# A change to a kernel

A Trainium2 kernel in raw Bass. Each change is traced through the code before it is run; then its result is given, and at the end why.

## The inputs

From the reference program:

~~~python
kernel_name = 'mk_dlrm_tower_d1_rec_r8_f91a1b'
~~~

The reference program's inputs, by name, type and shape:

~~~text
dense_ctx: float32 [2048, 16]
ids: int32 [2048, 39]
tbl_0: float32 [1000, 16]
tbl_1: float32 [1000, 16]
tbl_2: float32 [125000, 16]
tbl_3: float32 [12500, 16]
tbl_4: float32 [12500, 16]
tbl_5: float32 [1000, 16]
tbl_6: float32 [125000, 16]
tbl_7: float32 [12500, 16]
tbl_8: float32 [125000, 16]
tbl_9: float32 [12500, 16]
tbl_10: float32 [1000, 16]
tbl_11: float32 [1250, 16]
tbl_12: float32 [125000, 16]
tbl_13: float32 [125000, 16]
tbl_14: float32 [1000, 16]
tbl_15: float32 [12500, 16]
tbl_16: float32 [125000, 16]
tbl_17: float32 [1000, 16]
tbl_18: float32 [1250, 16]
tbl_19: float32 [1250, 16]
tbl_20: float32 [125000, 16]
tbl_21: float32 [125000, 16]
tbl_22: float32 [12500, 16]
tbl_23: float32 [12500, 16]
tbl_24: float32 [1000, 16]
tbl_25: float32 [1000, 16]
tbl_26: float32 [125000, 16]
tbl_27: float32 [1250, 16]
tbl_28: float32 [125000, 16]
tbl_29: float32 [125000, 16]
tbl_30: float32 [12500, 16]
tbl_31: float32 [12500, 16]
tbl_32: float32 [1000, 16]
tbl_33: float32 [125000, 16]
tbl_34: float32 [1000, 16]
tbl_35: float32 [125000, 16]
tbl_36: float32 [12500, 16]
tbl_37: float32 [1000, 16]
tbl_38: float32 [12500, 16]
W_top1: float32 [272, 512]
b_top1: float32 [512]
W_top2: float32 [512, 256]
b_top2: float32 [256]
W_top3: float32 [256, 1]
L0_rec_W0: float32 [128, 1521]
L0_rec_W1: float32 [128, 4992]
~~~

## The kernel

This version passes the check below.

~~~python
import numpy as np
import concourse.bass as bass
from concourse import mybir
from contextlib import ExitStack
F = 39
D = 16
B = 2048
H = 128
KT = (F + 1) // 2
ROWS = F
CYCLE = F
FO = F + 1
TB = 128
TILES = B // TB
CB = 32
COLS = CB * D
CPT = TB // CB
CHUNKS = B // CB
HALF = 2 * COLS
HALVES = CHUNKS // 2
Q = COLS // 128
QB = CB // Q
ET = 4
DPB = D // ET
H1, H2 = 512, 256
M1, M2 = H1 // 128, H2 // 128
GAP = 32
E_SLOTS = 2
RG = 4
KR = 128 // RG
RB = QB // RG
HB = TB // 2
VOCAB, VK = 1000, 8
VP = VOCAB // VK
SETS = (((0, 5, 10), (1,)), ((14, 24, 34),), ((17, 25), (32, 37)))
LOOKED = tuple(f for parts in SETS for part in parts for f in part)
GATHERED = tuple(f for f in range(F) if f not in LOOKED)
NS = len(LOOKED)
SET_FIRST = tuple(sum(len(p) for q in SETS[:n] for p in q) for n in range(len(SETS) + 1))
SET_MAX = max(SET_FIRST[n + 1] - SET_FIRST[n] for n in range(len(SETS)))
STARTS = ((0, 0, 0), (1, 2, 3), (6, 12, 7), (31, 23, 22))
MIXED = (0, 13)
BASES = STARTS + (MIXED,)
PAIRS = ((0, 1), (0, 2), (0, 3), (0, 4), (1, 2), (1, 3), (2, 3))
NT = len(PAIRS)
R = 3 * F
LOOK_AT = (2, 3, 0)
E_AT = ((1, 1), (1, 2), (1, 3), (2, 0))
GROUPS = ((0, 1, 2, 0), (0, 3, 2, 2), (1, 2, 2, 4), (2, 3, 1, 6))
NG = len(GROUPS)
NATIVE = 3
LOADS = sum(map(len, BASES))
LAYER1 = ((5, 5, 3, 3), (0, 0, 0, 2), (1, 3, 1, 1), (4, 4, 3, 4))
def after(engine, semaphore, value):
    if value > 0:
        engine.wait_ge(semaphore, value)
def tile_rows(k):
    return len(BASES[PAIRS[k][1]]) * F
def in_parts(n):
    _, _, count, first = GROUPS[n]
    return range(first, first + count - (first + count - 1 == NATIVE))
def layer1_step(c, p):
    order = [(n, m) for n in (1, 2, 3, 0) for m in range(4)]
    first = 0
    for n, m in order:
        if (n, m) == (c, p):
            return range(first, first + LAYER1[c][p])
        first += LAYER1[n][m]
def weight_runs():
    for k, (a, b) in enumerate(PAIRS):
        for n in range(len(BASES[b])):
            shift = (BASES[b][n] - BASES[a][n]) % F
            start = BASES[a][n]
            if shift >= KT:
                shift, start = F - shift, BASES[b][n]
            yield n * F, k, start, shift, F - start
            if start:
                yield n * F + F - start, k, 0, shift, start
def cin_tower(nc, dense_t, ids, tables, w_top1, b_top1, w_top2, b_top2, w_top3, w0, w1,
              select, identity, e_scratch, out):
    f32, f32r, i32, bf16 = mybir.dt.float32, mybir.dt.float32r, mybir.dt.int32, mybir.dt.bfloat16
    ALU = mybir.AluOpType
    ACT = mybir.ActivationFunctionType
    rows_scratch = e_scratch.rearrange("b d x -> (b d x)")[0:B * D * FO].rearrange("(b d f) -> b d f", d=D, f=FO)
    runs = list(weight_runs())
    ctx = ExitStack()
    with ctx:
        def sb(name, shape, dt=f32):
            return ctx.enter_context(nc.sbuf_tensor(name, shape, dt))
        def ps(name, shape, dt=f32):
            return ctx.enter_context(nc.psum_tensor(name, shape, dt))
        def sem(name):
            return ctx.enter_context(nc.semaphore(name))
        ident = sb("ident", [128, 128])
        w0_hi = sb("w0_hi", [R, NT, H], f32r)
        w0_lo = sb("w0_lo", [R, NT, H], f32r)
        w0_native = sb("w0_native", [R, H])
        w1T = sb("w1T", [H, F, H])
        wt1_cin = sb("wt1_cin", [128, 2, H1])
        wt1_dense = sb("wt1_dense", [3 * GAP, H1], f32r)
        wt2 = sb("wt2", [128, M1, H2])
        wt3 = sb("wt3", [128, M2])
        bias1 = sb("bias1", [128, M1])
        bias2 = sb("bias2", [128, M2])
        dense_now = sb("dense_now", [3 * GAP, TB])
        dense_parts = sb("dense_parts", [3 * GAP, TB], f32r)
        row_number = sb("row_number", [128, 1])
        k_number = sb("k_number", [128, VK])
        numbers_i = sb("numbers_i", [128, 1 + VK], i32)
        id_row = sb("id_row", [128, TILES, NS])
        id_turned = sb("id_turned", [128, 2, TB], bf16)
        id_spread = sb("id_spread", [VP, NS, TB], bf16)
        id_k = sb("id_k", [128, NS, TILES])
        tab = sb("tab", [VP, NS, VK * D])
        one_hot = [sb(f"one_hot{n}", [VP, SET_MAX, TB]) for n in range(2)]
        k_mask = sb("k_mask", [128, NS, VK])
        masked = sb("masked", [128, SET_MAX, VK, D])
        ids_sb = sb("ids_sb", [128, TILES, F], i32)
        e_rows = [sb(f"e_rows{n}", [128, F * D]) for n in range(E_SLOTS)]
        e_d = sb("e_d", [128, D, 2 * F + 1])
        eT = sb("eT", [2 * F, TB, D])
        bases = [sb(f"bases{n}", [R, len(BASES), HALF]) for n in range(2)]
        products = sb("products", [R, NT, COLS])
        product_hi = sb("product_hi", [R, NT, COLS], f32r)
        product_lo = sb("product_lo", [R, NT, COLS], f32r)
        x1 = sb("x1", [H, COLS])
        x1T = sb("x1T", [128, Q, H])
        e_diag = [sb(f"e_diag{n}", [128, RB, Q, FO]) for n in range(2)]
        G = sb("G", [H, FO, 2 * TB])
        z2 = sb("z2", [H, TB])
        h1 = sb("h1", [128, M1, TB])
        h2 = sb("h2", [128, M2, TB])
        y = id_turned[0:1, :, :].rearrange("p n b -> p (n b)").bitcast(f32)
        id_scratch = nc.dram_tensor("id_scratch", (TILES, NS, TB), bf16, kind="Internal").ap()
        staging = G[:, :, :].rearrange("p f b -> p (f b)")
        w0_both = staging[0:R, 0:2 * NT * H].rearrange("p (a k h) -> p a k h", a=2, k=NT)
        w0_sum = w0_both[:, 0, :, :]
        wt1_dense_f = staging[0:3 * GAP, 2 * NT * H:2 * NT * H + H1]
        id_part = staging[:, 2 * NT * H + H1:2 * NT * H + H1 + 2 * NS * TILES].bitcast(i32).rearrange("p (a t s) -> p a t s", a=2, s=NS)
        x1_ps = ps("x1_ps", [H, COLS])
        x1T_ps = ps("x1T_ps", [128, COLS])
        aux_ps = ps("aux_ps", [128, COLS])
        g_ps = [ps(f"g_ps{n}", [128, Q, RB, FO]) for n in range(RG)]
        z2_ps = ps("z2_ps", [128, TB])
        mlp_ps = x1T_ps[:, :].rearrange("p (m b) -> p m b", b=TB)
        ident_loaded = sem("ident_loaded")
        ids_loaded = [sem(f"ids_loaded{n}") for n in range(2)]
        zeroed = sem("zeroed")
        w0_loaded = sem("w0_loaded")
        w0_step = sem("w0_step")
        w0_split = sem("w0_split")
        w1_loaded = sem("w1_loaded")
        wt1_dense_loaded = sem("wt1_dense_loaded")
        wt1_dense_split = sem("wt1_dense_split")
        tab_loaded = sem("tab_loaded")
        numbers_made = sem("numbers_made")
        id_parts_made = sem("id_parts_made")
        lookup_ready = sem("lookup_ready")
        id_turned_in_ps = sem("id_turned_in_ps")
        id_turned_ready = sem("id_turned_ready")
        id_stored = sem("id_stored")
        id_spread_ready = sem("id_spread_ready")
        one_hot_ready = sem("one_hot_ready")
        k_mask_ready = sem("k_mask_ready")
        looked_in_ps = sem("looked_in_ps")
        masked_ready = sem("masked_ready")
        looked_up = sem("looked_up")
        dense_loaded = sem("dense_loaded")
        dense_hi_ready = sem("dense_hi_ready")
        dense_split = sem("dense_split")
        mlp_loaded = sem("mlp_loaded")
        gathered = [sem(f"gathered{n}") for n in range(E_SLOTS)]
        e_d_ready = sem("e_d_ready")
        e_stored = sem("e_stored")
        eT_in_ps = sem("eT_in_ps")
        eT_ready = sem("eT_ready")
        bases_ready = [sem(f"bases_ready{n}") for n in range(2)]
        product_ready = sem("product_ready")
        hi_ready = sem("hi_ready")
        lo_ready = sem("lo_ready")
        contracted = sem("contracted")
        x1_ready = sem("x1_ready")
        x1T_in_ps = sem("x1T_in_ps")
        x1T_ready = sem("x1T_ready")
        e_diag_ready = [sem(f"e_diag_ready{n}") for n in range(2)]
        e_diag_zeroed = sem("e_diag_zeroed")
        g_in_ps = sem("g_in_ps")
        g_ready = sem("g_ready")
        z2_in_ps = sem("z2_in_ps")
        z2_ready = sem("z2_ready")
        h1_in_ps = sem("h1_in_ps")
        h1_ready = sem("h1_ready")
        h2_in_ps = sem("h2_in_ps")
        h2_ready = sem("h2_ready")
        y_in_ps = sem("y_in_ps")
        y_ready = sem("y_ready")
        y_stored = sem("y_stored")
        block = ctx.enter_context(nc.Block())
        @block.sync
        def _(sp):
            def store_e(t):
                sp.wait_ge(e_d_ready, t + 1)
                sp.dma_start(rows_scratch[t * TB:(t + 1) * TB, :, :], e_d[:, :, F:2 * F + 1]).then_inc(e_stored, 16)
            def load_bases(u):
                sp.wait_ge(eT_ready, u // 2 * ET + (u % 2 + 1) * (ET // 2))
                after(sp, product_ready, (u - 1) * 2 * NG)
                half = eT[:, :, :].rearrange("r b d -> r (b d)")[:, u % 2 * HALF:(u % 2 + 1) * HALF]
                for a, starts in enumerate(BASES):
                    for n, start in enumerate(starts):
                        sp.dma_start(bases[u % 2][n * F:(n + 1) * F, a, :],
                                     half[start:start + F, :]).then_inc(bases_ready[u % 2], 16)
            def spread(g):
                sp.wait_ge(e_stored, (g // CPT + 1) * 16)
                sp.wait_ge(e_diag_zeroed, 2)
                after(sp, g_in_ps, RG * (g - 1))
                rows = rows_scratch[g * CB:(g + 1) * CB, :, :].rearrange("(r q n) d f -> r n d q f", r=RG, n=RB)
                for r in range(RG):
                    for n in range(RB):
                        sp.dma_start(e_diag[g % 2][r * KR + n * D:r * KR + (n + 1) * D, n, :, :],
                                     rows[r, n]).then_inc(e_diag_ready[g % 2], 16)
            def spread_ids(t):
                sp.wait_ge(id_stored, 32)
                after(sp, one_hot_ready, t * len(SETS))
                sp.dma_start(id_spread[:, :, :], id_scratch[t:t + 1, :, :].to_broadcast([VP, NS, TB])).then_inc(id_spread_ready, 16)
            def load_dense(t):
                after(sp, dense_split, t)
                for n in range(3 * GAP // D):
                    sp.dma_start(dense_now[n * D:(n + 1) * D, :], dense_t[:, t * TB:(t + 1) * TB]).then_inc(dense_loaded, 16)
            def store_y(t):
                sp.wait_ge(y_ready, t + 1)
                sp.dma_start(out.rearrange("b o -> o b")[:, t * TB:(t + 1) * TB], y).then_inc(y_stored, 16)
            tile_ids = ids.rearrange("(t b) f -> b t f", b=TB)
            sp.dma_start(ids_sb[:, 0:1, :], tile_ids[:, 0:1, :]).then_inc(ids_loaded[0], 16)
            sp.dma_start(ids_sb[:, 1:TILES, :], tile_ids[:, 1:TILES, :]).then_inc(ids_loaded[1], 16)
            sp.dma_start(ident[:, :], identity).then_inc(ident_loaded, 16)
            for n, f in enumerate(LOOKED):
                sp.dma_start(tab[:, n, :], tables[f].rearrange("(p k) d -> p (k d)", k=VK)).then_inc(tab_loaded, 16)
            sp.wait_ge(zeroed, 1)
            for n in range(3):
                sp.dma_start(wt1_dense_f[n * GAP:n * GAP + D, :], w_top1[2 * H:2 * H + D, :]).then_inc(wt1_dense_loaded, 16)
            sp.dma_start(w1T[:, :, :], w1).then_inc(w1_loaded, 16)
            sp.dma_start(wt1_cin[:, :, :], w_top1[0:2 * H, :].rearrange("(k p) n -> p k n", p=128)).then_inc(mlp_loaded, 16)
            sp.dma_start(wt2[:, :, :], w_top2.rearrange("(k p) n -> p k n", p=128)).then_inc(mlp_loaded, 16)
            sp.dma_start(wt3[:, :], w_top3).then_inc(mlp_loaded, 16)
            sp.dma_start(bias1[:, :], b_top1).then_inc(mlp_loaded, 16)
            sp.dma_start(bias2[:, :], b_top2).then_inc(mlp_loaded, 16)
            sp.wait_ge(id_turned_ready, 2)
            rows_of_ids = id_scratch.rearrange("t s b -> (t s) b")
            sp.dma_start(rows_of_ids[0:128, :], id_turned[:, 0, :]).then_inc(id_stored, 16)
            sp.dma_start(rows_of_ids[128:TILES * NS, :], id_turned[0:TILES * NS - 128, 1, :]).then_inc(id_stored, 16)
            spread_ids(0)
            spread_ids(1)
            store_e(0)
            sp.wait_ge(zeroed, 3)
            load_bases(0)
            for g in range(CHUNKS):
                t, c = divmod(g, CPT)
                if g % 2 == 0 and g // 2 + 1 < HALVES:
                    load_bases(g // 2 + 1)
                spread(g)
                if c == 1 and t + 1 < TILES:
                    store_e(t + 1)
                if c == 0 and t >= 3:
                    store_y(t - 3)
                if c == 1 and t >= 1:
                    load_dense(t - 1)
                if c == 1 and t + 2 < TILES:
                    spread_ids(t + 2)
            store_y(TILES - 3)
            load_dense(TILES - 1)
            store_y(TILES - 2)
            store_y(TILES - 1)
            sp.wait_ge(y_stored, 16 * TILES)
        @block.gpsimd
        def _(pool):
            nc.gpsimd.iota(numbers_i[:, 0:1], pattern=[[0, 1]], base=0, channel_multiplier=1).then_inc(numbers_made, 1)
            nc.gpsimd.iota(numbers_i[:, 1:1 + VK], pattern=[[1, VK]], base=0, channel_multiplier=0).then_inc(numbers_made, 1)
            for t in range(TILES):
                if t <= 1:
                    pool.wait_ge(ids_loaded[t], 16)
                after(pool, e_d_ready, t - E_SLOTS + 1)
                for f in GATHERED:
                    nc.gpsimd.indirect_dma_start(
                        out=e_rows[t % E_SLOTS][:, f * D:(f + 1) * D], out_offset=None, in_=tables[f],
                        in_offset=bass.IndirectOffsetOnAxis(ap=ids_sb[:, t, f:f + 1], axis=0),
                    ).then_inc(gathered[t % E_SLOTS], 16)
        @block.tensor
        def _(pe):
            def look_up(t, n):
                pe.wait_ge(one_hot_ready, t * len(SETS) + n + 1)
                after(pe, masked_ready, t * len(SETS) + n)
                if n == 0:
                    after(pe, eT_ready, t * ET)
                for m, s in enumerate(range(SET_FIRST[n], SET_FIRST[n + 1])):
                    last = nc.tensor.matmul(aux_ps[:, m * TB:(m + 1) * TB], one_hot[(t * len(SETS) + n) % 2][:, m, :], tab[:, s, :], start=True, stop=True)
                last.then_inc(looked_in_ps, 1)
            def transpose_e(t, n):
                pe.wait_ge(e_d_ready, t + 1)
                after(pe, eT_ready, t * ET + n)
                half, first = n // 2 * HB, n % 2 * (D // 2)
                for m in range(D // 2):
                    last = nc.tensor.transpose(aux_ps[0:2 * F, m * HB:(m + 1) * HB], e_d[half:half + HB, first + m, 0:2 * F],
                                               ident[half:half + HB, half:half + HB])
                last.then_inc(eT_in_ps, 1)
            def contract(g, n):
                if n == 0:
                    after(pe, x1_ready, g)
                pe.wait_ge(hi_ready, g * NG + n + 1)
                if NATIVE in range(GROUPS[n][3], GROUPS[n][3] + GROUPS[n][2]):
                    r = tile_rows(NATIVE)
                    nc.tensor.matmul(x1_ps[:, :], w0_native[0:r, :], products[0:r, NATIVE, :], start=False, stop=False)
                for k in in_parts(n):
                    nc.tensor.matmul(x1_ps[:, :], w0_hi[:, k, :], product_hi[:, k, :], start=(k == 0), stop=False)
                    nc.tensor.matmul(x1_ps[:, :], w0_lo[:, k, :], product_hi[:, k, :], start=False, stop=False)
                pe.wait_ge(lo_ready, g * NG + n + 1)
                for k in in_parts(n):
                    last = nc.tensor.matmul(x1_ps[:, :], w0_hi[:, k, :], product_lo[:, k, :], start=False, stop=(k == NT - 1))
                last.then_inc(contracted, 1)
            def transpose_x1(g):
                pe.wait_ge(x1_ready, g + 1)
                after(pe, x1T_ready, g)
                t, c = divmod(g + 1, CPT)
                if c == 2:
                    after(pe, h1_ready, M1 * (t - 1))
                if c == 3:
                    after(pe, h2_ready, M2 * (t - 1))
                if c == 0:
                    after(pe, y_ready, t - 2)
                for q in range(Q):
                    last = nc.tensor.transpose(x1T_ps[:, q * 128:(q + 1) * 128], x1[:, q * 128:(q + 1) * 128], ident[:, :])
                last.then_inc(x1T_in_ps, 1)
            def make_g(g):
                pe.wait_ge(x1T_ready, g + 1)
                pe.wait_ge(e_diag_ready[g % 2], (g // 2 + 1) * 16 * QB)
                after(pe, g_ready, RG * g)
                for q in range(Q):
                    for r in range(RG):
                        last = nc.tensor.matmul(g_ps[r][:, q, :, :], x1T[r * KR:(r + 1) * KR, q, :],
                                                e_diag[g % 2][r * KR:(r + 1) * KR, :, q, :], start=True, stop=True)
                        if q == Q - 1:
                            last.then_inc(g_in_ps, 1)
            def layer1(t, fields):
                for j in fields:
                    if j == 0:
                        pe.wait_ge(g_ready, RG * CPT * (t + 1))
                        after(pe, z2_ready, t)
                    last = nc.tensor.matmul(z2_ps[:, :], w1T[:, j, :], G[:, j, t % 2 * TB:(t % 2 + 1) * TB],
                                            start=(j == 0), stop=(j == F - 1))
                    if j == F - 1:
                        last.then_inc(z2_in_ps, 1)
            def mlp1(t, m):
                if m == 0:
                    pe.wait_ge(z2_ready, t + 1)
                    pe.wait_ge(dense_split, t + 1)
                    after(pe, x1T_ready, min(CHUNKS, (t + 2) * CPT + 1))
                cols = slice(m * 128, (m + 1) * 128)
                nc.tensor.matmul(mlp_ps[:, m, :], wt1_cin[:, 0, cols], G[:, F, t % 2 * TB:(t % 2 + 1) * TB], start=True, stop=False)
                nc.tensor.matmul(mlp_ps[:, m, :], wt1_dense[:, cols], dense_parts[:, :], start=False, stop=False)
                nc.tensor.matmul(mlp_ps[:, m, :], wt1_cin[:, 1, cols], z2[:, :], start=False, stop=True).then_inc(h1_in_ps, 1)
            def mlp2(t, p):
                if p == 0:
                    pe.wait_ge(h1_ready, (t + 1) * M1)
                    after(pe, x1T_ready, min(CHUNKS, (t + 2) * CPT + 2))
                m = p // 2
                for k in (p % 2 * 2, p % 2 * 2 + 1):
                    last = nc.tensor.matmul(mlp_ps[:, m, :], wt2[:, k, m * 128:(m + 1) * 128], h1[:, k, :],
                                            start=(k == 0), stop=(k == M1 - 1))
                if p == 3:
                    last.then_inc(h2_in_ps, 1)
            def mlp3(t):
                pe.wait_ge(h2_ready, (t + 1) * M2)
                after(pe, x1T_ready, min(CHUNKS, (t + 2) * CPT + 3))
                for k in range(M2):
                    last = nc.tensor.matmul(mlp_ps[0:1, 2, :], wt3[:, k:k + 1], h2[:, k, :], start=(k == 0), stop=(k == M2 - 1))
                last.then_inc(y_in_ps, 1)
            def filler(g, p):
                t, c = divmod(g, CPT)
                done = t - 1 if c else t - 2
                if 0 <= done < TILES:
                    layer1(done, layer1_step(c, p))
                if 0 <= t - 2 < TILES:
                    if c == 1 and p >= 2:
                        for m in range(2 * (p - 2), 2 * (p - 1)):
                            mlp1(t - 2, m)
                    if c == 2 and p >= 2:
                        mlp2(t - 2, 2 * (p - 2))
                        mlp2(t - 2, 2 * (p - 2) + 1)
                    if c == 3 and p == 3:
                        mlp3(t - 2)
                if (c, p) in E_AT and t + 1 < TILES:
                    transpose_e(t + 1, E_AT.index((c, p)))
                if p == 2 and c in LOOK_AT:
                    n = LOOK_AT.index(c)
                    ahead = t + 2 if c else t + 1
                    if ahead < TILES and not (ahead == 1 and n < 2):
                        look_up(ahead, n)
            pe.wait_ge(ident_loaded, 16)
            pe.wait_ge(lookup_ready, 1)
            nc.tensor.transpose(aux_ps[:, 0:TB], id_row[:, :, :].rearrange("b t s -> b (t s)")[:, 0:128], ident[:, :])
            nc.tensor.transpose(aux_ps[0:TILES * NS - 128, TB:2 * TB], id_row[:, :, :].rearrange("b t s -> b (t s)")[:, 128:TILES * NS],
                                ident[:, :]).then_inc(id_turned_in_ps, 1)
            pe.wait_ge(id_turned_ready, 2)
            pe.wait_ge(tab_loaded, 16 * NS)
            for n in range(len(SETS)):
                look_up(0, n)
            for n in range(ET):
                transpose_e(0, n)
            for n in range(2):
                look_up(1, n)
            pe.wait_ge(w0_split, 2)
            for g in range(CHUNKS + 2 * CPT):
                if g < CHUNKS:
                    contract(g, 0)
                filler(g, 0)
                if 0 <= g - 1 < CHUNKS:
                    transpose_x1(g - 1)
                if g < CHUNKS:
                    contract(g, 1)
                filler(g, 1)
                if g < CHUNKS:
                    contract(g, 2)
                if g == CPT + 1:
                    pe.wait_ge(w1_loaded, 16)
                if g == 2 * CPT + 1:
                    pe.wait_ge(mlp_loaded, 5 * 16)
                    pe.wait_ge(wt1_dense_split, 2)
                filler(g, 2)
                if g < CHUNKS:
                    contract(g, 3)
                if 0 <= g - 1 < CHUNKS:
                    make_g(g - 1)
                filler(g, 3)
        @block.scalar
        def _(act):
            def copy_eT(t, n):
                act.wait_ge(eT_in_ps, t * ET + n + 1)
                if n % 2 == 0:
                    after(act, bases_ready[n // 2], t * 16 * LOADS)
                half, first = n // 2 * HB, n % 2 * (D // 2)
                nc.scalar.copy(eT[:, half:half + HB, first:first + D // 2],
                               aux_ps[0:2 * F, :].rearrange("r (d b) -> r b d", b=HB)).then_inc(eT_ready, 1)
            def round_products(g, n):
                first, count = in_parts(n)[0], len(in_parts(n))
                act.wait_ge(product_ready, g * NG + n + 1)
                after(act, contracted, (g - 1) * NG + n + 1)
                nc.scalar.copy(product_hi[:, first:first + count, :], products[:, first:first + count, :]).then_inc(hi_ready, 1)
            def copy_x1(g):
                act.wait_ge(contracted, (g + 1) * NG)
                after(act, x1T_in_ps, g)
                nc.scalar.copy(x1[:, :].rearrange("h (q r x) -> h r q x", q=Q, r=RG),
                               x1_ps[:, :].rearrange("h (r q x) -> h r q x", q=Q, r=RG)).then_inc(x1_ready, 1)
            def copy_x1T(g):
                act.wait_ge(x1T_in_ps, g + 1)
                after(act, g_in_ps, RG * g)
                nc.scalar.copy(x1T[:, :, :].rearrange("p q i -> p (q i)"), x1T_ps[:, :]).then_inc(x1T_ready, 1)
            def copy_g(g, r):
                t, c = divmod(g, CPT)
                act.wait_ge(g_in_ps, RG * (g + 1))
                if c == 0 and r == 0:
                    after(act, h1_in_ps, M1 * (t - 1))
                first = t % 2 * TB + c * CB + r * QB
                nc.scalar.copy(G[:, :, first:first + QB], g_ps[r][:, :, :, :].rearrange("i q n f -> i f (q n)")).then_inc(g_ready, 1)
            def copy_z2(t):
                act.wait_ge(z2_in_ps, t + 1)
                after(act, h1_in_ps, M1 * t)
                nc.scalar.copy(z2[:, :], z2_ps[:, :]).then_inc(z2_ready, 1)
            def relu1(t, m):
                act.wait_ge(h1_in_ps, (t + 1) * M1)
                after(act, h2_in_ps, t)
                nc.scalar.activation(h1[:, m, :], mlp_ps[:, m, :], ACT.Relu, bias=bias1[:, m:m + 1]).then_inc(h1_ready, 1)
            def relu2(t):
                act.wait_ge(h2_in_ps, t + 1)
                after(act, y_in_ps, t)
                for m in range(M2):
                    nc.scalar.activation(h2[:, m, :], mlp_ps[:, m, :], ACT.Relu, bias=bias2[:, m:m + 1]).then_inc(h2_ready, 1)
            def copy_y(t):
                act.wait_ge(y_in_ps, t + 1)
                after(act, y_stored, 16 * t)
                nc.scalar.copy(y, mlp_ps[0:1, 2, :]).then_inc(y_ready, 1)
            act.wait_ge(zeroed, 1)
            for row, k, j, shift, count in runs:
                halves = 1 if shift == 0 else 2
                act.dma_start(w0_both[row:row + count, 0:halves, k, :],
                              w0[j:j + count, 0:halves, shift, :]).then_inc(w0_loaded, 16)
            for n in range(ET):
                copy_eT(0, n)
            round_products(0, 0)
            act.wait_ge(mlp_loaded, 5 * 16)
            act.wait_ge(w0_split, 2)
            act.wait_ge(wt1_dense_split, 2)
            round_products(0, 1)
            for g in range(CHUNKS + 2 * CPT):
                t, c = divmod(g, CPT)
                tower = 0 <= t - 2 < TILES
                if 0 <= g - 1 < CHUNKS:
                    copy_x1(g - 1)
                if tower and c == 2:
                    for m in range(M1):
                        relu1(t - 2, m)
                if tower and c == 3:
                    relu2(t - 2)
                if c == 0 and 0 <= t - 3 < TILES:
                    copy_y(t - 3)
                if tower and c == 1:
                    copy_z2(t - 2)
                if g < CHUNKS:
                    round_products(g, 2)
                if 0 <= g - 2 < CHUNKS:
                    copy_g(g - 2, 0)
                    copy_g(g - 2, 1)
                if g < CHUNKS:
                    round_products(g, 3)
                if 0 <= g - 1 < CHUNKS:
                    copy_x1T(g - 1)
                if 0 <= g - 2 < CHUNKS:
                    copy_g(g - 2, 2)
                if c == 1 and t + 1 < TILES:
                    copy_eT(t + 1, 0)
                if c == 2 and t + 1 < TILES:
                    copy_eT(t + 1, 3)
                if g + 1 < CHUNKS:
                    round_products(g + 1, 0)
                if 0 <= g - 2 < CHUNKS:
                    copy_g(g - 2, 3)
                if c == 1 and t + 1 < TILES:
                    copy_eT(t + 1, 1)
                if g + 1 < CHUNKS:
                    round_products(g + 1, 1)
                if c == 1 and t + 1 < TILES:
                    copy_eT(t + 1, 2)
            copy_y(TILES - 1)
        @block.vector
        def _(dve):
            def copy_e(t):
                dve.wait_ge(gathered[t % E_SLOTS], (t // E_SLOTS + 1) * 16 * len(GATHERED))
                dve.wait_ge(looked_up, (t + 1) * sum(map(len, SETS)))
                after(dve, eT_in_ps, ET * t)
                after(dve, e_stored, 16 * t)
                rows = e_rows[t % E_SLOTS][:, :].rearrange("b (n f d) -> b d n f", n=1, d=D)
                nc.vector.tensor_copy(e_d[:, :, 0:2 * F].rearrange("b d (n f) -> b d n f", f=F),
                                      rows.to_broadcast([TB, D, 2, F])).then_inc(e_d_ready, 1)
            def make_one_hot(t, n):
                if n == 0:
                    dve.wait_ge(id_spread_ready, (t + 1) * 16)
                m = t * len(SETS) + n
                after(dve, looked_in_ps, m - 1)
                nc.vector.tensor_scalar(one_hot[m % 2][:, 0:SET_FIRST[n + 1] - SET_FIRST[n], :], id_spread[:, SET_FIRST[n]:SET_FIRST[n + 1], :],
                                        row_number[0:VP, 0:1], None, ALU.is_equal).then_inc(one_hot_ready, 1)
            def make_k_mask(t):
                after(dve, masked_ready, t * len(SETS))
                nc.vector.tensor_tensor(k_mask[:, :, :], id_k[:, :, t:t + 1].to_broadcast([128, NS, VK]),
                                        k_number[:, :].rearrange("p (s k) -> p s k", s=1).to_broadcast([128, NS, VK]),
                                        ALU.is_equal).then_inc(k_mask_ready, 1)
            def pick_rows(t, n):
                dve.wait_ge(looked_in_ps, t * len(SETS) + n + 1)
                dve.wait_ge(k_mask_ready, t + 1)
                after(dve, looked_up, t * sum(map(len, SETS)) + sum(map(len, SETS[:n])))
                first, end = SET_FIRST[n], SET_FIRST[n + 1]
                nc.vector.tensor_tensor(masked[:, 0:end - first, :, :],
                                        aux_ps[:, 0:(end - first) * TB].rearrange("b (s k d) -> b s k d", k=VK, d=D),
                                        k_mask[:, first:end, :].rearrange("b s (k d) -> b s k d", d=1).to_broadcast([128, end - first, VK, D]),
                                        ALU.mult).then_inc(masked_ready, 1)
                dve.wait_ge(masked_ready, t * len(SETS) + n + 1)
                after(dve, e_d_ready, t - E_SLOTS + 1)
                fields = e_rows[t % E_SLOTS][:, :].rearrange("b (f d) -> b f d", d=D)
                m = 0
                for part in SETS[n]:
                    step = part[1] - part[0] if len(part) > 1 else 1
                    nc.vector.tensor_reduce(fields[:, part[0]:part[-1] + 1:step, :],
                                            masked[:, m:m + len(part), :, :].rearrange("b s k d -> b s d k"),
                                            mybir.AxisListType.X, ALU.add).then_inc(looked_up, 1)
                    m += len(part)
            def split_dense(t):
                dve.wait_ge(dense_loaded, (t + 1) * 16 * 3 * GAP // D)
                after(dve, h1_in_ps, M1 * t)
                nc.vector.tensor_copy(dense_parts[:, :], dense_now[:, :]).then_inc(dense_hi_ready, 1)
                dve.wait_ge(dense_hi_ready, t + 1)
                nc.vector.tensor_tensor(dense_parts[GAP:2 * GAP, :], dense_now[GAP:2 * GAP, :],
                                        dense_parts[GAP:2 * GAP, :].bitcast(f32), ALU.subtract).then_inc(dense_split, 1)
            def multiply(g, n):
                a, b, count, first = GROUPS[n]
                u = g // 2
                cols = slice(g % 2 * COLS, (g % 2 + 1) * COLS)
                dve.wait_ge(bases_ready[u % 2], (u // 2 + 1) * 16 * LOADS)
                after(dve, lo_ready, (g - 1) * NG + n + 1)
                if NATIVE in range(first, first + count):
                    after(dve, contracted, (g - 1) * NG + n + 1)
                nc.vector.tensor_tensor(products[:, first:first + count, :], bases[u % 2][:, b:b + count, cols],
                                        bases[u % 2][:, a:a + 1, cols].to_broadcast([R, count, COLS]),
                                        ALU.mult).then_inc(product_ready, 1)
            def lower_parts(g, n):
                first, count = in_parts(n)[0], len(in_parts(n))
                dve.wait_ge(hi_ready, g * NG + n + 1)
                after(dve, contracted, (g - 1) * NG + n + 1)
                nc.vector.tensor_tensor(product_lo[:, first:first + count, :], products[:, first:first + count, :],
                                        product_hi[:, first:first + count, :].bitcast(f32), ALU.subtract).then_inc(lo_ready, 1)
            nc.vector.memset(staging[0:R, 0:2 * NT * H + H1], 0.0).then_inc(zeroed, 1)
            for n in range(2):
                nc.vector.memset(bases[n][:, len(BASES) - 1, :], 0.0).then_inc(zeroed, 1)
            for n in range(2):
                nc.vector.memset(e_diag[n][:, :, :, :], 0.0).then_inc(e_diag_zeroed, 1)
            nc.vector.memset(e_d[:, :, 2 * F], 1.0)
            dve.wait_ge(numbers_made, 2)
            nc.vector.tensor_copy(row_number[:, :], numbers_i[:, 0:1])
            nc.vector.tensor_copy(k_number[:, :], numbers_i[:, 1:1 + VK])
            for n in range(2):
                dve.wait_ge(ids_loaded[n], 16)
            for n, f in enumerate(LOOKED):
                nc.vector.tensor_single_scalar(id_part[:, 0, :, n], ids_sb[:, :, f], 3, ALU.logical_shift_right)
                last = nc.vector.tensor_single_scalar(id_part[:, 1, :, n], ids_sb[:, :, f], VK - 1, ALU.bitwise_and)
            last.then_inc(id_parts_made, 1)
            dve.wait_ge(id_parts_made, 1)
            nc.vector.tensor_copy(id_row[:, :, :], id_part[:, 0, :, :]).then_inc(lookup_ready, 1)
            nc.vector.tensor_copy(id_k[:, :, :].rearrange("b s t -> b t s"), id_part[:, 1, :, :]).then_inc(lookup_ready, 1)
            dve.wait_ge(id_turned_in_ps, 1)
            nc.vector.tensor_copy(id_turned[:, 0, :], aux_ps[:, 0:TB]).then_inc(id_turned_ready, 1)
            nc.vector.tensor_copy(id_turned[0:TILES * NS - 128, 1, :], aux_ps[0:TILES * NS - 128, TB:2 * TB]).then_inc(id_turned_ready, 1)
            dve.wait_ge(lookup_ready, 2)
            make_k_mask(0)
            for n in range(len(SETS)):
                make_one_hot(0, n)
                pick_rows(0, n)
            dve.wait_ge(w0_loaded, 16 * len(runs))
            nc.vector.tensor_tensor(w0_sum, w0_sum, w0_both[:, 1, :, :], ALU.add).then_inc(w0_step, 1)
            dve.wait_ge(w0_step, 1)
            nc.vector.tensor_copy(w0_native[:, :], w0_sum[:, NATIVE, :])
            nc.vector.tensor_copy(w0_hi[:, :, :], w0_sum).then_inc(w0_split, 1)
            dve.wait_ge(w0_split, 1)
            nc.vector.tensor_tensor(w0_lo[:, :, :], w0_sum, w0_hi[:, :, :].bitcast(f32), ALU.subtract).then_inc(w0_split, 1)
            dve.wait_ge(wt1_dense_loaded, 48)
            nc.vector.tensor_copy(wt1_dense[:, :], wt1_dense_f).then_inc(wt1_dense_split, 1)
            dve.wait_ge(wt1_dense_split, 1)
            nc.vector.tensor_tensor(wt1_dense[2 * GAP:3 * GAP, :], wt1_dense_f[2 * GAP:3 * GAP, :],
                                    wt1_dense[2 * GAP:3 * GAP, :].bitcast(f32), ALU.subtract).then_inc(wt1_dense_split, 1)
            copy_e(0)
            make_k_mask(1)
            for n in range(2):
                make_one_hot(1, n)
                pick_rows(1, n)
            multiply(0, 0)
            for g in range(CHUNKS):
                t, c = divmod(g, CPT)
                set_at = LOOK_AT.index(c) if c in LOOK_AT else None
                ahead = t + 2 if c else t + 1
                looks = set_at is not None and ahead < TILES and not (ahead == 1 and set_at < 2)
                multiply(g, 1)
                lower_parts(g, 0)
                if looks:
                    make_one_hot(ahead, set_at)
                multiply(g, 2)
                lower_parts(g, 1)
                if c == 3 and t + 2 < TILES:
                    pick_rows(t + 2, 0)
                if c == 0 and 1 <= t and t + 1 < TILES:
                    pick_rows(t + 1, 1)
                if c == 0 and t >= 2:
                    split_dense(t - 2)
                if c == 1 and t + 1 < TILES:
                    pick_rows(t + 1, 2)
                    copy_e(t + 1)
                multiply(g, 3)
                lower_parts(g, 2)
                if c == 2 and t + 2 < TILES:
                    make_k_mask(t + 2)
                if g + 1 < CHUNKS:
                    multiply(g + 1, 0)
                lower_parts(g, 3)
            split_dense(TILES - 2)
            split_dense(TILES - 1)
_INS = ["dense_ctx", "ids"] + [f"tbl_{f}" for f in range(F)] + [
    "W_top1", "b_top1", "W_top2", "b_top2", "W_top3", "L0_rec_W0", "L0_rec_W1"]
def _constants():
    copies = np.zeros((2, FO, CYCLE), np.float32)
    copies[:, np.arange(CYCLE) % F, np.arange(CYCLE)] = 1.0
    return {"select": copies.reshape(2 * FO, -1), "identity": np.eye(128, dtype=np.float32)}
def kernel(**inputs):
    import concourse.bacc as _bacc
    from concourse.bass_utils import run_bass_kernel_spmd as _run
    nc = _bacc.Bacc("TRN2", target_bir_lowering=False, num_devices=1)
    arrays, aps = {}, {}
    given = {name: np.ascontiguousarray(inputs[name]) for name in _INS}
    given.update(_constants())
    w0 = given["L0_rec_W0"].reshape(H, F, F)
    tile, row = np.divmod(np.arange(KT * ROWS), ROWS)
    block, field = np.divmod(row, F)
    j, k = (field - block * KT) % F, (field + tile) % F
    both = np.stack([w0[:, j, k], w0[:, k, j]])
    given["L0_rec_W0"] = np.ascontiguousarray(both.reshape(2, H, KT, ROWS).transpose(3, 0, 2, 1))
    given["L0_rec_W1"] = np.ascontiguousarray(given["L0_rec_W1"].reshape(H, H, F).transpose(1, 2, 0))
    given["dense_ctx"] = np.ascontiguousarray(given["dense_ctx"].T)
    for name in ("b_top1", "b_top2", "W_top3"):
        given[name] = np.ascontiguousarray(given[name].reshape(-1, 128).T)
    for name, a in given.items():
        arrays[f"in_{name}_dram"] = a
        aps[name] = nc.dram_tensor(f"in_{name}_dram", a.shape, mybir.dt.from_np(a.dtype), kind="ExternalInput").ap()
    out = nc.dram_tensor("out_0_dram", (B, 1), mybir.dt.float32, kind="ExternalOutput").ap()
    e_scratch = nc.dram_tensor("e_scratch", (B, D, 2 * FO), mybir.dt.float32, kind="Internal").ap()
    cin_tower(nc, aps["dense_ctx"], aps["ids"], [aps[f"tbl_{f}"] for f in range(F)], aps["W_top1"], aps["b_top1"],
              aps["W_top2"], aps["b_top2"], aps["W_top3"], aps["L0_rec_W0"], aps["L0_rec_W1"],
              aps["select"], aps["identity"], e_scratch, out)
    r = _run(nc, [arrays], core_ids=[0])
    return r.results[0]["out_0_dram"]
~~~

## The check

Each version is built for the chip and then run in the instruction-level simulator with its race detector on. The run must end, and the outputs must be finite and agree with the reference within bounds. A version can fail by a data race, a semaphore race, a deadlock, NaN or inf, wrong values, a read of memory that it has not written, or a refusal by the build. The simulator fills memory that was never written with NaN and refuses most reads of bytes that still belong to an earlier tile.

## Change 1, to the kernel above

~~~diff
--- before.py
+++ after.py
@@ -38,24 +38,23 @@
 NS = len(LOOKED)
 SET_FIRST = tuple(sum(len(p) for q in SETS[:n] for p in q) for n in range(len(SETS) + 1))
 SET_MAX = max(SET_FIRST[n + 1] - SET_FIRST[n] for n in range(len(SETS)))
-STARTS = ((0, 0, 0), (1, 2, 3), (6, 12, 7), (31, 23, 22))
-MIXED = (0, 13)
+STARTS = ((0, 0, 0), (3, 18, 33), (7, 16, 25), (22, 28, 34))
+MIXED = (0, 13, 26)
 BASES = STARTS + (MIXED,)
 PAIRS = ((0, 1), (0, 2), (0, 3), (0, 4), (1, 2), (1, 3), (2, 3))
 NT = len(PAIRS)
-R = 3 * F
+BLOCKS = 3
+R = BLOCKS * F
 LOOK_AT = (2, 3, 0)
 E_AT = ((1, 1), (1, 2), (1, 3), (2, 0))
 GROUPS = ((0, 1, 2, 0), (0, 3, 2, 2), (1, 2, 2, 4), (2, 3, 1, 6))
 NG = len(GROUPS)
 NATIVE = 3
-LOADS = sum(map(len, BASES))
+LOADS = len(BASES)
 LAYER1 = ((5, 5, 3, 3), (0, 0, 0, 2), (1, 3, 1, 1), (4, 4, 3, 4))
 def after(engine, semaphore, value):
     if value > 0:
         engine.wait_ge(semaphore, value)
-def tile_rows(k):
-    return len(BASES[PAIRS[k][1]]) * F
 def in_parts(n):
     _, _, count, first = GROUPS[n]
     return range(first, first + count - (first + count - 1 == NATIVE))
@@ -68,14 +67,14 @@
         first += LAYER1[n][m]
 def weight_runs():
     for k, (a, b) in enumerate(PAIRS):
-        for n in range(len(BASES[b])):
+        for n in range(2 if BASES[b] is MIXED else BLOCKS):
             shift = (BASES[b][n] - BASES[a][n]) % F
             start = BASES[a][n]
             if shift >= KT:
                 shift, start = F - shift, BASES[b][n]
-            yield n * F, k, start, shift, F - start
+            yield n, k, start, shift, F - start
             if start:
-                yield n * F + F - start, k, 0, shift, start
+                yield BLOCKS * (F - start) + n, k, 0, shift, start
 def cin_tower(nc, dense_t, ids, tables, w_top1, b_top1, w_top2, b_top2, w_top3, w0, w1,
               select, identity, e_scratch, out):
     f32, f32r, i32, bf16 = mybir.dt.float32, mybir.dt.float32r, mybir.dt.int32, mybir.dt.bfloat16
@@ -117,8 +116,8 @@
         masked = sb("masked", [128, SET_MAX, VK, D])
         ids_sb = sb("ids_sb", [128, TILES, F], i32)
         e_rows = [sb(f"e_rows{n}", [128, F * D]) for n in range(E_SLOTS)]
-        e_d = sb("e_d", [128, D, 2 * F + 1])
-        eT = sb("eT", [2 * F, TB, D])
+        e_d = sb("e_d", [128, D, FO])
+        eT = sb("eT", [F, TB, D])
         bases = [sb(f"bases{n}", [R, len(BASES), HALF]) for n in range(2)]
         products = sb("products", [R, NT, COLS])
         product_hi = sb("product_hi", [R, NT, COLS], f32r)
@@ -131,6 +130,7 @@
         h1 = sb("h1", [128, M1, TB])
         h2 = sb("h2", [128, M2, TB])
         y = id_turned[0:1, :, :].rearrange("p n b -> p (n b)").bitcast(f32)
+        eT_scratch = nc.dram_tensor("eT_scratch", (TILES, 2 * F, TB, D), f32, kind="Internal").ap()
         id_scratch = nc.dram_tensor("id_scratch", (TILES, NS, TB), bf16, kind="Internal").ap()
         staging = G[:, :, :].rearrange("p f b -> p (f b)")
         w0_both = staging[0:R, 0:2 * NT * H].rearrange("p (a k h) -> p a k h", a=2, k=NT)
@@ -174,6 +174,7 @@
         e_stored = sem("e_stored")
         eT_in_ps = sem("eT_in_ps")
         eT_ready = sem("eT_ready")
+        eT_stored = [sem(f"eT_stored{n}") for n in range(2)]
         bases_ready = [sem(f"bases_ready{n}") for n in range(2)]
         product_ready = sem("product_ready")
         hi_ready = sem("hi_ready")
@@ -200,15 +201,21 @@
         def _(sp):
             def store_e(t):
                 sp.wait_ge(e_d_ready, t + 1)
-                sp.dma_start(rows_scratch[t * TB:(t + 1) * TB, :, :], e_d[:, :, F:2 * F + 1]).then_inc(e_stored, 16)
+                sp.dma_start(rows_scratch[t * TB:(t + 1) * TB, :, :], e_d[:, :, :]).then_inc(e_stored, 16)
+            def store_eT(t, h):
+                sp.wait_ge(eT_ready, t * ET + (h + 1) * (ET // 2))
+                rows = eT[:, h * HB:(h + 1) * HB, :]
+                for n in range(2):
+                    sp.dma_start(eT_scratch[t, n * F:(n + 1) * F, h * HB:(h + 1) * HB, :], rows).then_inc(eT_stored[h], 16)
             def load_bases(u):
-                sp.wait_ge(eT_ready, u // 2 * ET + (u % 2 + 1) * (ET // 2))
+                t, h = divmod(u, 2)
+                sp.wait_ge(eT_stored[h], (t + 1) * 32)
                 after(sp, product_ready, (u - 1) * 2 * NG)
-                half = eT[:, :, :].rearrange("r b d -> r (b d)")[:, u % 2 * HALF:(u % 2 + 1) * HALF]
                 for a, starts in enumerate(BASES):
-                    for n, start in enumerate(starts):
-                        sp.dma_start(bases[u % 2][n * F:(n + 1) * F, a, :],
-                                     half[start:start + F, :]).then_inc(bases_ready[u % 2], 16)
+                    step = starts[1] - starts[0]
+                    half = eT_scratch[t, starts[0]:starts[0] + 1, h * HB:(h + 1) * HB, :].rearrange("f b d -> f (b d)")
+                    blocks = bass.AP(half.tensor, half.offset, [[TB * D, F], [step * TB * D, BLOCKS], [1, HALF]])
+                    sp.dma_start(bases[u % 2][:, a, :], blocks).then_inc(bases_ready[u % 2], 16)
             def spread(g):
                 sp.wait_ge(e_stored, (g // CPT + 1) * 16)
                 sp.wait_ge(e_diag_zeroed, 2)
@@ -252,20 +259,26 @@
             spread_ids(1)
             store_e(0)
             sp.wait_ge(zeroed, 3)
+            for h in range(2):
+                store_eT(0, h)
             load_bases(0)
             for g in range(CHUNKS):
                 t, c = divmod(g, CPT)
+                if c == 2 and t + 1 < TILES:
+                    store_eT(t + 1, 0)
                 if g % 2 == 0 and g // 2 + 1 < HALVES:
                     load_bases(g // 2 + 1)
+                if c == 2 and t + 1 < TILES:
+                    store_eT(t + 1, 1)
                 spread(g)
                 if c == 1 and t + 1 < TILES:
                     store_e(t + 1)
-                if c == 0 and t >= 3:
-                    store_y(t - 3)
+                if c == 0 and t + 2 < TILES:
+                    spread_ids(t + 2)
                 if c == 1 and t >= 1:
                     load_dense(t - 1)
-                if c == 1 and t + 2 < TILES:
-                    spread_ids(t + 2)
+                if c == 2 and t >= 3:
+                    store_y(t - 3)
             store_y(TILES - 3)
             load_dense(TILES - 1)
             store_y(TILES - 2)
@@ -299,7 +312,7 @@
                 after(pe, eT_ready, t * ET + n)
                 half, first = n // 2 * HB, n % 2 * (D // 2)
                 for m in range(D // 2):
-                    last = nc.tensor.transpose(aux_ps[0:2 * F, m * HB:(m + 1) * HB], e_d[half:half + HB, first + m, 0:2 * F],
+                    last = nc.tensor.transpose(aux_ps[0:F, m * HB:(m + 1) * HB], e_d[half:half + HB, first + m, 0:F],
                                                ident[half:half + HB, half:half + HB])
                 last.then_inc(eT_in_ps, 1)
             def contract(g, n):
@@ -307,8 +320,7 @@
                     after(pe, x1_ready, g)
                 pe.wait_ge(hi_ready, g * NG + n + 1)
                 if NATIVE in range(GROUPS[n][3], GROUPS[n][3] + GROUPS[n][2]):
-                    r = tile_rows(NATIVE)
-                    nc.tensor.matmul(x1_ps[:, :], w0_native[0:r, :], products[0:r, NATIVE, :], start=False, stop=False)
+                    nc.tensor.matmul(x1_ps[:, :], w0_native[:, :], products[:, NATIVE, :], start=False, stop=False)
                 for k in in_parts(n):
                     nc.tensor.matmul(x1_ps[:, :], w0_hi[:, k, :], product_hi[:, k, :], start=(k == 0), stop=False)
                     nc.tensor.matmul(x1_ps[:, :], w0_lo[:, k, :], product_hi[:, k, :], start=False, stop=False)
@@ -435,10 +447,10 @@
             def copy_eT(t, n):
                 act.wait_ge(eT_in_ps, t * ET + n + 1)
                 if n % 2 == 0:
-                    after(act, bases_ready[n // 2], t * 16 * LOADS)
+                    after(act, eT_stored[n // 2], t * 32)
                 half, first = n // 2 * HB, n % 2 * (D // 2)
                 nc.scalar.copy(eT[:, half:half + HB, first:first + D // 2],
-                               aux_ps[0:2 * F, :].rearrange("r (d b) -> r b d", b=HB)).then_inc(eT_ready, 1)
+                               aux_ps[0:F, :].rearrange("r (d b) -> r b d", b=HB)).then_inc(eT_ready, 1)
             def round_products(g, n):
                 first, count = in_parts(n)[0], len(in_parts(n))
                 act.wait_ge(product_ready, g * NG + n + 1)
@@ -480,7 +492,7 @@
             act.wait_ge(zeroed, 1)
             for row, k, j, shift, count in runs:
                 halves = 1 if shift == 0 else 2
-                act.dma_start(w0_both[row:row + count, 0:halves, k, :],
+                act.dma_start(w0_both[row:row + BLOCKS * (count - 1) + 1:BLOCKS, 0:halves, k, :],
                               w0[j:j + count, 0:halves, shift, :]).then_inc(w0_loaded, 16)
             for n in range(ET):
                 copy_eT(0, n)
@@ -536,9 +548,7 @@
                 dve.wait_ge(looked_up, (t + 1) * sum(map(len, SETS)))
                 after(dve, eT_in_ps, ET * t)
                 after(dve, e_stored, 16 * t)
-                rows = e_rows[t % E_SLOTS][:, :].rearrange("b (n f d) -> b d n f", n=1, d=D)
-                nc.vector.tensor_copy(e_d[:, :, 0:2 * F].rearrange("b d (n f) -> b d n f", f=F),
-                                      rows.to_broadcast([TB, D, 2, F])).then_inc(e_d_ready, 1)
+                nc.vector.tensor_copy(e_d[:, :, 0:F], e_rows[t % E_SLOTS][:, :].rearrange("b (f d) -> b d f", d=D)).then_inc(e_d_ready, 1)
             def make_one_hot(t, n):
                 if n == 0:
                     dve.wait_ge(id_spread_ready, (t + 1) * 16)
@@ -599,7 +609,7 @@
                 nc.vector.memset(bases[n][:, len(BASES) - 1, :], 0.0).then_inc(zeroed, 1)
             for n in range(2):
                 nc.vector.memset(e_diag[n][:, :, :, :], 0.0).then_inc(e_diag_zeroed, 1)
-            nc.vector.memset(e_d[:, :, 2 * F], 1.0)
+            nc.vector.memset(e_d[:, :, F], 1.0)
             dve.wait_ge(numbers_made, 2)
             nc.vector.tensor_copy(row_number[:, :], numbers_i[:, 0:1])
             nc.vector.tensor_copy(k_number[:, :], numbers_i[:, 1:1 + VK])
~~~

### Trace

1. The hunks, in order.
   - Constants: new `STARTS`, a three-entry `MIXED`, `BLOCKS = 3`, `LOADS = 5`; `tile_rows` is removed.
   - `weight_runs`: rows become interleaved (`n`, then `BLOCKS * (F - start) + n`), with two blocks for `MIXED`.
   - Buffers: `e_d` is [128,16,40], `eT` is [39,128,16], and DRAM `eT_scratch` is (16,78,128,16).
   - New semaphores `eT_stored[0..1]`.
   - SP: `store_e` writes all of `e_d`; `store_eT` is new; `load_bases` issues 5 DMAs through `bass.AP`.
   - SP loop: `store_eT` at c=2, `spread_ids` moves from c=1 to c=0, `store_y` from c=0 to c=2.
   - PE: transposes read 39 columns; the native matmul uses all rows.
   - ACT: `copy_eT` waits on `eT_stored`; the w0 DMA writes partitions with step 3.
   - DVE: `copy_e` writes one copy; the memset of ones moves to column F.

2. Do the new starts still cover every shift 0..19 once? Pair (0,1): 3, 18, 33→6. (0,2): 7, 16, 25→14. (0,3): 22→17, 28→11, 34→5. (0,4): 0, 13. (1,2): 4, 37→2, 31→8. (1,3): 19, 10, 1. (2,3): 15, 12, 9. The union is 0 to 19, each once. `PAIRS` and `GROUPS` are unchanged, so `multiply` pairs the same bases.

3. Does weight row match product row? A base DMA walks source dims `[TB * D, F]`, `[step * TB * D, BLOCKS]`, `[1, HALF]`, so destination row 3i+n receives scratch row start0 + i + n·step. Steps are 0, 15, 9, 6 and 13, and each triple is evenly spaced (3,18,33; 7,16,25; 22,28,34; 0,13,26). Row 3i+n thus holds field (start_n+i) mod 39. The first weight run starts at row n with j=start; the second starts at i=F-start, row 3(F-start)+n, j=0. They agree. The slice `row:row + BLOCKS * (count - 1) + 1:BLOCKS` for n=2, count=39 ends at 117 = R, inside the tile.

4. Are the scratch reads in bounds? Largest rows are start0+38+2·step: 38, 71, 63, 72, 64, all below 78. The offset includes t and h·64·16; one run is HALF = 1024 = 64·16 elements. Every element is written: `store_eT` writes rows 0..38 and 39..77 for half h. The destination `bases[u % 2][:, a, :]` is [117,1024] against a [39,3,1024] source, both 119808 elements in the same order. Whether the builder demands equal shapes is not printed. A zero step occurs only on the source, which the Trainium skill's DMA page allows, since a source may repeat.

5. Is a partition step of 3 in the w0 DMA legal? The Trainium skill's DMA page says the partition comes from dim 0 and faults later dims that step partitions; here the step is in dim 0, and source and destination are both [count, halves, 128]. ACT waits `zeroed` 1 first, so the zero fill precedes. `w0_loaded` is still awaited at `16 * len(runs)`.

6. Does the third block of `MIXED` corrupt sums? `bases[:, 4, :]` rows with n=2 now hold real fields, so the products are finite. Their weights stay at the memset zero because `range(2 if BASES[b] is MIXED else BLOCKS)` loads none. `w0_native` is copied over all R rows, so the full-height native matmul reads written bytes. The contribution is zero.

7. `e_d` and `eT` shapes. `copy_e` writes [128,16,39] from e_rows as b d f. The transposes give [39,64], eight per pass, filling 512 aux columns; `copy_eT` maps them to [39,64,8]. `e_d` column 39 is set to 1.0 by DVE before `copy_e(0)`, and `store_e` sends 40 columns to a 40-wide scratch row. All agree.

8. Is every reuse of `eT` ordered? `store_eT(t,h)` waits `eT_ready` 4t+2(h+1), then two DMAs add 32. `copy_eT(t+1,0)` waits `eT_stored[0]` ≥ 32(t+1), `copy_eT(t+1,2)` the same on index 1. Copies 1 and 3 follow them on ACT. Two DMAs share the semaphore, but only the full 32 is awaited, and tile t+1's pair cannot start before that full count was met. The intermediate-count hazard on the DMA page therefore does not arise. Scratch is per tile, so it has no write-after-read.

9. `bases_ready`: 5 DMAs add 80, awaited as (u//2+1)·80. For u=2 the load waits `product_ready` 8, the end of chunk 1, the last reader of bases[0]; for u=31 it waits 240, the end of chunk 59. The first load follows `zeroed` 3, so the memset of the last base is earlier.

10. Could `store_eT(t+1,1)` before `spread(g)` close a cycle at c=2? At g=2 it needs `eT_ready` 8, hence `copy_eT(1,3)` in ACT's trip 2. That lies behind `round_products(2,3)`, `copy_g(0,·)` and `copy_x1T(1)`. These need `multiply(2,3)`, `make_g(0)` and PE's `transpose_x1(1)`. `make_g(1)` needs `spread(1)`, already issued; `spread(2)` is first needed by `make_g(2)` in PE's trip 3. DVE's trip 2 needs `id_spread_ready` 48, and `spread_ids(2)` was issued at g=0. No cycle. A middle tile adds `relu1(t-2)`, which needs `mlp1` at c=1 and a dense load issued a tile earlier.

11. Could the earlier `spread_ids` stall? At g=0 it waits `one_hot_ready` 6, met by `make_one_hot(1,2)` in DVE trip 0, which needs bases 0 (issued) and `looked_in_ps` 4. At g=4 it waits 9, met by `make_one_hot(2,2)` in trip 4, with bases 2 and 3 issued and `spread(3)`, `spread(4)` out. That wait also protects `id_spread` from overwriting before tile t+1's readers finish.

12. `store_y` at c=2: `copy_y(t-3)` at tile t, c=0 waits `y_stored` 16(t-3), met by `store_y(t-4)` at tile t-1, c=2. That store waits `copy_y(t-4)` at tile t-1, c=0. At t=15 it stores 12; the tail stores 13, 14, 15. All 16 are stored once.

13. The last tile: `store_eT` stops at t+1=15, and the loads stop at u=31. The two added semaphores are few, and SBUF use shrinks.

14. Weighing. No race, cycle or wrong index was found. The riskiest new access is the base load from `eT_scratch`, closed by `sp.wait_ge(eT_stored[h], (t + 1) * 32)`. What remains is the differing DMA shapes and the step-3 partition write, which the builder could refuse. The forecast is a pass.

Verdict before the run: it passes the check (chance of passing: 84 in 100).

### Result

The version passed the check.

## Why change 1 passed

A near version failed with a semaphore race:

~~~text
SemaphoreRace: SP (I-94) waits for semaphore $133 eT_stored >= 32, which can be met by SP (I-88) (incremented it to 16), SP (I-89) (incremented it to 32) and also by SP (I-91) (incremented it to 48), SP (I-92) (incremented it to 64): on hardware the wait may pass after either.
~~~

From that version to this one (the hunks that bear on the fault; 5 others are left out):

~~~diff
--- before.py
+++ after.py
@@ -176,5 +175,5 @@
         eT_in_ps = sem("eT_in_ps")
         eT_ready = sem("eT_ready")
-        eT_stored = sem("eT_stored")
+        eT_stored = [sem(f"eT_stored{n}") for n in range(2)]
         bases_ready = [sem(f"bases_ready{n}") for n in range(2)]
         product_ready = sem("product_ready")
@@ -208,15 +207,14 @@
                 rows = eT[:, h * HB:(h + 1) * HB, :]
                 for n in range(2):
-                    sp.dma_start(eT_scratch[t, n * F:(n + 1) * F, h * HB:(h + 1) * HB, :], rows).then_inc(eT_stored, 16)
+                    sp.dma_start(eT_scratch[t, n * F:(n + 1) * F, h * HB:(h + 1) * HB, :], rows).then_inc(eT_stored[h], 16)
             def load_bases(u):
                 t, h = divmod(u, 2)
-                sp.wait_ge(eT_stored, (u + 1) * 32)
+                sp.wait_ge(eT_stored[h], (t + 1) * 32)
                 after(sp, product_ready, (u - 1) * 2 * NG)
                 for a, starts in enumerate(BASES):
                     step = starts[1] - starts[0]
                     half = eT_scratch[t, starts[0]:starts[0] + 1, h * HB:(h + 1) * HB, :].rearrange("f b d -> f (b d)")
-                    blocks = bass.AP(half.tensor, half.offset, [[step * TB * D, len(starts)], [TB * D, F], [1, HALF]])
-                    sp.dma_start(bases[u % 2][0:len(starts) * F, a, :],
-                                 blocks).then_inc(bases_ready[u % 2], 16)
+                    blocks = bass.AP(half.tensor, half.offset, [[TB * D, F], [step * TB * D, BLOCKS], [1, HALF]])
+                    sp.dma_start(bases[u % 2][:, a, :], blocks).then_inc(bases_ready[u % 2], 16)
             def spread(g):
                 sp.wait_ge(e_stored, (g // CPT + 1) * 16)
@@ -451,5 +448,5 @@
                 act.wait_ge(eT_in_ps, t * ET + n + 1)
                 if n % 2 == 0:
-                    after(act, eT_stored, 32 * (2 * (t - 1) + n // 2 + 1) if t else 0)
+                    after(act, eT_stored[n // 2], t * 32)
                 half, first = n // 2 * HB, n % 2 * (D // 2)
                 nc.scalar.copy(eT[:, half:half + HB, first:first + D // 2],
~~~

The easiest place to break was the wait before the first base load. SP calls `store_eT(0, 0)` and `store_eT(0, 1)` in turn, with only a wait on `eT_ready` between their DMAs, and each call issues two DMAs that add 16 apiece.

In the near version all four DMAs raised one `eT_stored`, and `load_bases(0)` waited for `(u + 1) * 32`, that is 32. The message says this wait at I-94 can be met by I-88 and I-89 and also by I-91 and I-92. Likely I-88/I-89 are half 0, I-91/I-92 half 1 and I-94 the wait of `load_bases(0)`. Half 1's completions could fill the count while the half 0 rows in `eT_scratch` were still unwritten.

Here the DMAs raise `eT_stored[h]` and the load waits `sp.wait_ge(eT_stored[h], (t + 1) * 32)`, so only half h's own pair can count. The next pair on that index stays behind: `store_eT(t + 1, h)` needs `eT_ready` counts from copies that come after `after(act, eT_stored[n // 2], t * 32)` in ACT's order.

The rule is in the message; the Trainium skill's DMA page states the same hazard for DMAs in flight that share a semaphore. The interleaved rows also agree: base row 3i+n meets the weight rows that `weight_runs` yields.

The trace in hindsight. The forecast was right. Step 8 decided it: index h receives only its own half's two DMAs, and the next tile's pair waits behind the full 32(t+1). Step 9 gives the matching product waits, 8 for u=2 and 240 for u=31, which recount correctly.

Step 10 is false in one detail: copy 3 "lies behind `round_products(2,3)`, `copy_g(0,·)` and `copy_x1T(1)`". In ACT's trip 2 only `copy_g(0, 0)`, `copy_g(0, 1)` and `copy_g(0, 2)` precede `copy_eT(1, 3)`; `copy_g(0, 3)` follows it. The finding of no cycle stands.

The doubts of steps 4 and 14, the [117,1024] destination against a [39,3,1024] source and the step-3 partition write, are settled for the build and the simulator. No run on the chip is shown.

To carry over. When DMAs that store separate halves can be in flight together and a wait counts one half alone, not the total of both, check that this wait's semaphore is raised only by the half it guards, and that the next pair on it cannot start before the full count was met.
